# A change to a kernel

A Trainium2 kernel in raw Bass. Each change is traced through the code before it is run; then its result is given, and at the end why.

## The inputs

From the reference program:

~~~python
kernel_name = 'mk_decoder_preln_d1_seqx_r8_9c7a1d'
~~~

The reference program's inputs, by name, type and shape:

~~~text
x: float32 [4, 512, 128]
ctx_768: float32 [4, 32, 96]
L0_attn_W_q: float32 [128, 128]
L0_attn_W_dkv: float32 [128, 32]
L0_attn_W_uk: float32 [32, 128]
L0_attn_W_uv: float32 [32, 128]
L0_attn_W_o: float32 [128, 128]
L0_attn_ln_gamma: float32 [32]
L0_attn_ln_beta: float32 [32]
L0_xattn_Wq: float32 [128, 512]
L0_xattn_Wk: float32 [96, 512]
L0_xattn_Wv: float32 [96, 512]
L0_xattn_Wo: float32 [512, 128]
L0_xattn_bo: float32 [128]
L0_ffn_w_gate: float32 [352, 128]
L0_ffn_w_up: float32 [352, 128]
L0_ffn_w_down: float32 [128, 352]
~~~

## The kernel

This version passes the check below. Parts that the changes do not touch are left out, as marked.

~~~python
import concourse.bass as bass
from concourse import mybir
from contextlib import ExitStack
B, S, DM = 4, 512, 128
P = 128
NT = S // P
H, HD = 16, 8
LAT = 32
NG, GH = 4, 4
XH, XD, XK, CW = 8, 64, 32, 96
XI = XH * XD
FF = 352
BLK = 16
FFB = FF // BLK
WALL = 3 * P + 3 * P + FF
R = 4
RX = R + 1
G2 = 2
EPS = 1e-5
SCALE = float(HD) ** -0.5
XSCALE = float(XD) ** -0.5
ROUND = 1.5 * 2.0 ** 22
BIT_DOWN = 1.0 - 2.0 ** -24
NEG = -1.0e30
SPLIT = 6 * HD
Q_PARTS = [(0, 3), (0, 2), (0, 1)]
K_PARTS = [(0, 0, 0), (1, 1), (2,)]
OFF = [0, 512, 1024, 896]
MX_BANK, PV_BANK = 4, 7
NSLOT = B * NG
STAGGER = 2
LEAD = 6
LAST = (B - 1) * NT
SPACE = 2 * RX * P + R * (9 * P + 4 * XH * XK + 3 * FF + 3 * P)
MAX_STEPS = [((0, 3),), ((0, 4),), ((0, 5), (0, 6)), ((0, 7), (0, 8)), ((0, 9),), ((0, 10), (0, 11)), (), ((1, 0),),
             ((1, 1),), ((1, 2),)]
PAIR_STEPS = [((0, 2),), (), ((0, 3),), ((0, 4),), ((0, 5),), (), (), ((1, 0),), ((1, 1),), ()]
SCORE_STEPS = [0, 1, 3, 5, 6, 8]
MASK_STEPS = [4, 9]
HALF = 64
TWO_MINUS_ONES = -(1.0 + 0xBF80 * 2.0 ** -23)
MAX_PARTS, MAX_ROWS = 6, 7
WHEN = {"stats": (0, 0), "rstd": (0, 0), "xn": (0, 2), "xnT": (0, 3), "lat": (0, 4), "lat_stats": (0, 8),
# ... lines 44 to 47 left out
VALUES_IN = (1, 0)
def value_steps(n):
    if n < NSLOT - 2:
        return (5, 7, 8, 9, 9, 10, 11)
    return (2, 4, 5, 7, 8, 9, 9) if n < NSLOT - 1 else (0, 1, 2, 3, 3, 4, 4)
def value_work(n, u, steps):
    work = []
    for m in (n - 2, n - 1):
        if 0 <= m < NSLOT:
            work += [(m, i) for i in steps if 10 * (m + 1) + value_steps(m)[i] == 10 * n + u]
    return work
EARLY = 8
SET_UP = [(1, 1), (1, 4), (1, 8)]
MAX_UNITS = [(3, 0, 0, 1), (3, 1, 0, 1), (3, 0, 1, 1), (3, 1, 1, 1), (2, 0, 0, 1), (2, 1, 0, 1), (2, 0, 1, 1),
             (2, 1, 1, 1), (1, 0, 0, 2), (1, 1, 0, 2), (0, 0, 0, 2), (0, 1, 0, 2)]
def decoder_layer(nc, x, ctx_768, L0_attn_W_q, L0_attn_W_dkv, L0_attn_W_uk, L0_attn_W_uv, L0_attn_W_o,
# ... lines 64 to 66 left out
    ALU, ACT, AX = mybir.AluOpType, mybir.ActivationFunctionType, mybir.AxisListType
    parts_dram = nc.dram_tensor("parts_dram", (2, 6, H * HD, S), bf16).ap()
    ctx = ExitStack()
    with ctx:
        def sb(name, shape, dt=f32):
            return ctx.enter_context(nc.sbuf_tensor(name, shape, dt))
        def pb(name, cols=512, dt=f32):
            return ctx.enter_context(nc.psum_tensor(name, [P, cols], dt))
# ... lines 75 to 89 left out
        def early(shape):
            return carve("early", shape)
        def late(shape):
            return carve("late", shape)
        def sem(name):
            return ctx.enter_context(nc.semaphore(name))
# ... lines 96 to 101 left out
        wo = sb("wo", [P, DM])
# ... lines 103 to 125 left out
        ident = sb("ident", [P, P])
# ... lines 127 to 131 left out
        xin = sb("xin", [P, B, NT, DM])
# ... lines 133 to 158 left out
        attT = late([P, R, P])
        x1 = late([P, R, DM])
        x1b = late([P, RX, DM])
        stats2 = sb("stats2", [P, R, 6])
        mv2 = sb("mv2", [P, R, 2])
# ... lines 164 to 174 left out
        x2 = late([P, RX, DM])
        stats3 = sb("stats3", [P, R, 6])
        mv3 = sb("mv3", [P, R, 2])
# ... lines 178 to 192 left out
        outr = sb("outr", [P, NT, DM])
# ... lines 194 to 198 left out
        banks = misc + stp + mxp + [pvp]
        def bank_of(k, side):
            return side if k < LAST else 2 + k % NT
# ... lines 202 to 214 left out
        stored = [sem(f"stored{t}") for t in range(NT)]
        def wait(eng, name, value):
            if not isinstance(value, int):
                eng.wait_ge(s[name], value)
                eng.nop(nofuse=True)
            elif value > 0:
                eng.wait_ge(s[name], value)
        def blocks(ap):
            return ap.rearrange("p (a c) -> p a c", c=BLK)
        def spread(ap, n):
            return ap.unsqueeze(2).to_broadcast([P, ap.shape[1], n])
        def rope_sum(eng, ops, b, side):
            n = 2 * b + side
            wait(eng, "turned_d", n + 1)
            ops.tensor_tensor(roped[:, side, :], turned[:, side, 0, :], turned[:, side, 1, :], ALU.add)\
                .then_inc(s["roped_d"], 1)
        def part_rest(eng, ops, b, side):
            n = 2 * b + side
            wait(eng, "high_d", n + 1)
            ops.tensor_tensor(rest[:, side, :], roped[:, side, :], parts[:, side, 0, :], ALU.subtract)\
                .then_inc(s["rest_d"], 1)
        def part_low(eng, ops, b, side):
            n = 2 * b + side
            wait(eng, "mid_d", n + 1)
            ops.tensor_tensor(parts[:, side, 2, :], rest[:, side, :], parts[:, side, 1, :], ALU.subtract)\
                .then_inc(s["low_d"], 1)
        block = ctx.enter_context(nc.Block())
        def in_range(k):
            return 0 <= k < NSLOT
        def row_work(n, u):
            work = []
            for k in range(B * NT):
                first = 10 * (k + 5) if k < LAST else 10 * (LAST + 5) - LEAD + STAGGER * (k - LAST)
                at = 10 * n + u - first
                if 0 <= at < 40:
                    work.append(("abcd"[at // 10], k, at % 10))
            return sorted(work, key=lambda w: ("dcab".index(w[0]), w[1]))
        @block.sync
        def _(sp):
            def load_x(b):
                sp.dma_start(xin[:, b, :, :], x[b].rearrange("(t p) n -> p t n", p=P)).then_inc(x_loaded[b], 16)
            def store_parts(b, side):
# ... lines 257 to 260 left out
                for n, lot in enumerate((Q_PARTS, K_PARTS)[side]):
# ... lines 262 to 265 left out
                    else:
                        src = parts[:, side, n:n + 1, :].to_broadcast([P, width, S])
                    sp.dma_start(dst, src).then_inc(s["parts_stored" + str(side)], 16)
                    at += width
            def load_stacks(b, half):
                wait(sp, "st_mm", 6 * (NG * b - 2 + 2 * half))
                if b == 0:
                    wait(sp, "ones_ready", 2)
                for side, stack in ((0, qs), (1, ks)):
                    wait(sp, "parts_stored" + str(side), 48 * (b + 1))
                    src = parts_dram[side].rearrange("a (d h) n -> (a d) h n", h=H)
                    for r in range(2):
                        sp.dma_start(stack[HALF * r:HALF * r + SPLIT, 4 * half:4 * half + 4, :],
                                     src[:, 8 * half + r:8 * half + 8:2, :])\
                            .then_inc(s[("q_half", "k_half")[side] + str(half)], 16)
            def place_max(n):
                wait(sp, "nrows_d", n + 1)
                c = GH // 2 * (n % NG)
                for r in range(2):
                    sp.dma_start(qs[HALF * r + SPLIT:HALF * r + SPLIT + 2, c:c + GH // 2, :],
                                 nrows[GH * r:GH * r + GH, :]).then_inc(s["nrows_placed"], 16)
            def store(k):
                wait(sp, "outr_d", k + 1)
                b, t = k // NT, k % NT
                sp.dma_start(out0[b, t * P:(t + 1) * P, :], outr[:, t, :]).then_inc(stored[t], 16)
            load_x(0)
            sp.dma_start(wdkv[:, :], L0_attn_W_dkv).then_inc(s["attn_w_loaded"], 16)
# ... lines 293 to 296 left out
            for dst, src in ((context[:, :], ctx_768.rearrange("b k c -> (b k) c")), (xwq[:, :], L0_xattn_Wq),
                             (xwk[:, :], L0_xattn_Wk), (xwv[:, :], L0_xattn_Wv),
                             (xwo[:, :, :], L0_xattn_Wo.rearrange("(c p) n -> p c n", p=P)),
                             (bo[:, :], L0_xattn_bo.rearrange("(a n) -> a n", a=1).to_broadcast([P, DM]))):
                sp.dma_start(dst, src).then_inc(s["xattn_w_loaded"], 16)
            for at, src in ((0, L0_ffn_w_gate), (3 * P, L0_ffn_w_up)):
                sp.dma_start(wraw[:, at:at + 2 * P].rearrange("p (c k) -> p c k", c=2),
                             src[0:2 * P].rearrange("(c p) k -> p c k", p=P)).then_inc(s["ffn_w_loaded"], 16)
                sp.dma_start(wraw[0:FF - 2 * P, at + 2 * P:at + 3 * P], src[2 * P:FF]).then_inc(s["ffn_w_loaded"], 16)
            sp.dma_start(wraw[:, 6 * P:WALL], L0_ffn_w_down).then_inc(s["ffn_w_loaded"], 16)
            store_parts(0, 0)
# ... lines 308 to 325 left out
            for t in range(NT):
                sp.wait_ge(stored[t], 16 * B)
        @block.gpsimd
        def _(pool):
# ... lines 330 to 336 left out
            g.memset(causal[:, :], 0.0).then_inc(s["consts_ready"], 1)
            pool.wait_ge(s["consts_ready"], 1)
            for m in (ident, identb):
                g.affine_select(out=m[:, :], in_=m[:, :], compare_op=ALU.not_equal, fill=1.0, base=0,
# ... lines 341 to 343 left out
            g.memset(latT[:, :], 0.0).then_inc(s["consts_ready"], 1)
            def rstd_of(mv, var, rstd, name, sl, n):
                wait(pool, "mv" + name, n + 1)
                g.tensor_scalar(var[:, sl], mv[:, sl, 1], EPS, None, ALU.add).then_inc(s["var" + name], 1)
                wait(pool, "var" + name, n + 1)
                g.tensor_tensor(rstd[:, sl], var[:, sl], halfneg[:, sl], ALU.pow).then_inc(s["rstd" + name], 1)
            def mask_probs(n, pair):
                wait(pool, "probs_d", 6 * n + 3 * pair + 3)
                for j in range(NT):
                    m = probs[n % 2][:, 2 * pair:2 * pair + 2, OFF[j]:OFF[j] + P]
                    last = g.affine_select(out=m, in_=m, compare_op=ALU.is_ge, fill=0.0, base=0,
                                           pattern=[[0, 2], [1, P]], channel_multiplier=-1)
                last.then_inc(s["masked_d"], 1)
            def stage_a(k, u):
                r = k % R
                if u == 5:
                    rstd_of(mv2, var2, rstd2, "2_d", slice(r, r + 1), k)
                    wait(pool, "x1_d", k + 1)
                    wait(pool, "x2_d", k - RX + 1)
                    g.tensor_tensor(x1b[:, k % RX, :], x1[:, r, :], bo[:, :], ALU.add).then_inc(s["x1b_d"], 1)
            def stage_b(k, u):
                r = k % R
                if u == 4:
                    wait(pool, "xrden_d", k + 1)
                    wait(pool, "xprobT_mm", k - R + 1)
                    g.tensor_tensor(xprob[:, r, :].rearrange("p (h k) -> p h k", k=XK), xexp[:, r, :, :],
                                    spread(xrden[:, r, :], XK), ALU.mult).then_inc(s["xprob_d"], 1)
                if u == 7:
                    rstd_of(mv3, var3, rstd3, "3_d", slice(r, r + 1), k)
                if u == 9:
                    wait(pool, "recipx_d", k + 1)
                    wait(pool, "dqx_d", k - R + 1)
                    g.tensor_tensor(blocks(normx[:, r, :]), blocks(xn3[:, r, :]), spread(recipx[:, r, :], BLK),
                                    ALU.mult).then_inc(s["normx_d"], 1)
            def finish_fp4(norm, expo, scale, dst, sum_name, round_name, dq_name, n):
                wait(pool, sum_name, n + 1)
                g.tensor_tensor(norm, norm, expo, ALU.subtract).then_inc(s[round_name], 1)
                wait(pool, round_name, n + 1)
                g.tensor_tensor(blocks(dst), blocks(norm), spread(scale, BLK), ALU.mult).then_inc(s[dq_name], 1)
            def stage_c(k, u):
                r = k % R
                if u == 0:
                    wait(pool, "dqxT_mm", k - R + 1)
                    finish_fp4(normx[:, r, :], expx[:, r, :], scalex[:, r, :], dqx[:, r, :], "sumx_d", "roundx_d",
                               "dqx_d", k)
                if u == 7:
                    wait(pool, "reciph_d", k + 1)
                    g.tensor_tensor(blocks(tanh[:, r, :]), blocks(hid[:, r, :]), spread(reciph[:, r, :], BLK),
                                    ALU.mult).then_inc(s["normh_d"], 1)
                if u == 9:
                    finish_fp4(tanh[:, r, :], gated[:, r, :], scaleh[:, r, :], hid[:, r, :], "sumh_d", "roundh_d",
                               "dqh_d", k)
            def project(b, g_, u):
                if (g_, u) == WHEN["rstd"]:
                    rstd_of(mv1, var1, rstd1, "1_d", slice(0, NT), b)
                if (g_, u) == WHEN["lat_rstd"]:
                    rstd_of(mvl, varl, rstdl, "l_d", slice(0, NT), b)
                if (g_, u) == WHEN["sum0"]:
                    rope_sum(pool, g, b, 0)
                if (g_, u) == WHEN["rest0"]:
                    part_rest(pool, g, b, 0)
                if (g_, u) == WHEN["sum1"]:
                    rope_sum(pool, g, b, 1)
                if (g_, u) == WHEN["low0"]:
                    part_low(pool, g, b, 0)
                if (g_, u) == WHEN["rest1"]:
                    part_rest(pool, g, b, 1)
                if (g_, u) == WHEN["low1"]:
                    part_low(pool, g, b, 1)
            def weights():
                pool.wait_ge(s["w_recip"], 1)
                g.tensor_tensor(blocks(wnorm[:, :]), blocks(wraw[:, :]), spread(wrecip[:, :], BLK), ALU.mult)\
                    .then_inc(s["w_norm"], 1)
                finish_fp4(wnorm[:, :], wexp[:, :], wscale[:, :], wraw[:, :], "w_sum", "w_round", "w_dq", 0)
            project(0, *WHEN["rstd"])
            project(0, *WHEN["lat_rstd"])
            pool.wait_ge(s["latn_d"], 1)
            g.memset(kx[:, :, :, :], 0.0)
            g.memset(vx[:, :, :, :], 0.0).then_inc(s["cross_ready"], 1)
# ... lines 423 to 435 left out
        def _(act):
            def copy(dst, src, scale=1.0):
                return nc.scalar.activation(dst, src, ACT.Copy, scale=scale)
            for dst, src in ((gamma[:, :], L0_attn_ln_gamma.rearrange("(p a) -> p a", a=1)),
                             (beta[:, :], L0_attn_ln_beta.rearrange("(p a) -> p a", a=1)),
                             (cos[:, :], rope_cos), (sin[:, :], rope_sin), (wo[:, :], L0_attn_W_o)):
                act.dma_start(dst, src).then_inc(s["attn_w_loaded"], 16)
            def high_part(b, side):
                n = 2 * b + side
                wait(act, "roped_d", n + 1)
                wait(act, "parts_stored" + str(side), 48 * b)
                copy(parts[:, side, 0, :], roped[:, side, :]).then_inc(s["high_d"], 1)
            def mid_part(b, side):
                n = 2 * b + side
                wait(act, "rest_d", n + 1)
                copy(parts[:, side, 1, :], rest[:, side, :]).then_inc(s["mid_d"], 1)
            def project(b, g, u):
                if (g, u) == WHEN["xnT"]:
                    act.wait_ge(s["xnT_mm"], b + 1)
                    copy(xnT[:, :], misc[0][:, :]).then_inc(s["xnT_d"], 1)
                if (g, u) == WHEN["lat"]:
                    act.wait_ge(s["lat_mm"], b + 1)
                    wait(act, "latn_d", b)
                    copy(lat[:, :, :], misc[0][:, 0:NT * LAT].rearrange("p (t l) -> p t l", l=LAT))\
                        .then_inc(s["lat_d"], 1)
                if (g, u) == WHEN["latT"]:
                    act.wait_ge(s["latT_mm"], b + 1)
                    wait(act, "v_mm", b)
                    nc.scalar.activation(latT[0:LAT, :], misc[0][0:LAT, :], ACT.Identity, bias=beta[:, :],
                                         scale=gamma[:, :]).then_inc(s["latT_d"], 1)
                for side in range(2):
                    if (g, u) == WHEN[f"swap{side}"]:
                        act.wait_ge(s["cos_d"], 2 * b + side + 1)
                        wait(act, "low_d", 2 * b + side - 1)
                        copy(turned[0:P // 2, side, 1, :], banks[MX_BANK][P // 2:P, :])
                        copy(turned[P // 2:P, side, 1, :], banks[MX_BANK][0:P // 2, :]).then_inc(s["swapped_d"], 1)
                if (g, u) == WHEN["high0"]:
                    high_part(b, 0)
                if (g, u) == WHEN["mid0"]:
                    mid_part(b, 0)
                if (g, u) == WHEN["high1"]:
                    high_part(b, 1)
                if (g, u) == WHEN["mid1"]:
                    mid_part(b, 1)
            def values_in(b):
                act.wait_ge(s["v_mm"], b + 1)
                wait(act, "pv_mm", NG * b)
                copy(va[:, :, :, 0:HD], misc[0][:, :].rearrange("p (t h d) -> p t h d", t=NT, d=HD))\
                    .then_inc(s["va_d"], 1)
            def set_up(step):
                m = misc[(step + 1) % 2]
                act.wait_ge(s["set_mm"], step + 1)
                if step == 0:
                    copy(contextT[:, :], m[0:CW, 0:P]).then_inc(s["set_evac"], 1)
                elif step in (1, 2):
                    src = m[:, :].rearrange("p (c k) -> p c k", c=XI // P)
                    dst = (kx, vx)[step - 1]
                    copy(dst[0:XD, 0, :, :], src[0:XD])
                    copy(dst[XD:P, 1, :, :], src[XD:P]).then_inc(s["set_evac"], 1)
                elif step == 3:
                    copy(xwqT[:, :, :], m[:, :].rearrange("p (c k) -> p c k", c=XI // P)).then_inc(s["set_evac"], 1)
                elif step in (4, 5):
                    for i in range(4):
# ... lines 499 to 501 left out
                elif step in (6, 7):
                    copy(vwo[:, step - 6, :, :], m[:, :].rearrange("p (b n) -> p b n", b=B)).then_inc(s["set_evac"], 1)
                elif step in (8, 9):
                    copy(wguT[:, step - 8, :], m[:, 0:FF]).then_inc(s["set_evac"], 1)
                else:
                    copy(wdT[:, 0:2, :], m[:, 0:2 * P].rearrange("p (c n) -> p c n", c=2))
                    copy(wdT[0:FF - 2 * P, 2, :], m[0:FF - 2 * P, 2 * P:3 * P]).then_inc(s["set_evac"], 1)
            def exp_unit(n, u):
                act.wait_ge(s["st_mm"], 6 * n + u + 1)
                if u == 0:
                    wait(act, "pv_mm", n - 1)
                pair, k = u // 3, u % 3
                w = (512, 512, 256)[k]
                nc.scalar.activation(probs[n % 2][:, 2 * pair:2 * pair + 2, 512 * k:512 * k + w],
                                     st2[:, :].rearrange("p (h q) -> p h q", h=2)[:, :, 0:w], ACT.Exp, scale=SCALE)\
                    .then_inc(s["probs_d"], 1)
            def max_rows(n):
                act.wait_ge(s["nrows_mm"], n + 1)
                wait(act, "nrows_placed", 32 * n)
                copy(nrows[:, :], banks[MX_BANK + 2][0:2 * GH, 0:S // 2].bitcast(bf16)).then_inc(s["nrows_d"], 1)
            def values_out(n):
                act.wait_ge(s["pv_mm"], n + 1)
                wait(act, "oTT_mm", n - 1)
                copy(oT[:, n % G2, :], pvp[:, :]).then_inc(s["oT_d"], 1)
            def stage_a(k, u):
                r = k % R
                if u == 2:
                    act.wait_ge(s["attT_mm"], k + 1)
                    wait(act, "o_mm", k - R + 1)
                    copy(attT[:, r, :], banks[bank_of(k, 0)][:, 0:P]).then_inc(s["attT_d"], 1)
                if u == 9:
                    act.wait_ge(s["xn2T_mm"], k + 1)
                    wait(act, "sim_mm", k - R + 1)
                    copy(xn2T[:, r, :], banks[bank_of(k, 0)][:, 0:P]).then_inc(s["xn2T_d"], 1)
            def stage_b(k, u):
                r = k % R
                if u == 2:
                    act.wait_ge(s["xsh_d"], k + 1)
                    wait(act, "xprob_d", k - R + 1)
                    nc.scalar.activation(xexp[:, r, :, :], xsh[:, r, :, :], ACT.Exp).then_inc(s["xexp_d"], 1)
                if u == 5:
                    act.wait_ge(s["xprobT_mm"], k + 1)
                    wait(act, "xo_mm", k - R + 1)
                    copy(xprobT[:, r, :], banks[bank_of(k, 0)][:, 0:2 * P]).then_inc(s["xprobT_d"], 1)
            def stage_c(k, u):
                r = k % R
                if u == 3:
                    act.wait_ge(s["dqxT_mm"], k + 1)
                    wait(act, "up_mm", k - R + 1)
                    copy(dqxT[:, r, :], banks[bank_of(k, 1)][:, 0:P]).then_inc(s["dqxT_d"], 1)
                if u == 4:
                    act.wait_ge(s["gate_mm"], k + 1)
                    wait(act, "dqh_d", k - R + 1)
                    nc.scalar.activation(tanh[:, r, :], banks[bank_of(k, 1)][:, 0:FF], ACT.Tanh, scale=0.5)\
                        .then_inc(s["tanh_d"], 1)
            def stage_d(k, u):
                r = k % R
                if u == 1:
                    act.wait_ge(s["dqhT_mm"], k + 1)
                    wait(act, "down_mm", k - R + 1)
                    copy(dqhT[:, r, 0:2 * P], banks[bank_of(k, 1)][:, 0:2 * P])
                    copy(dqhT[0:FF - 2 * P, r, 2 * P:3 * P], banks[bank_of(k, 1)][0:FF - 2 * P, 2 * P:3 * P])\
                        .then_inc(s["dqhT_d"], 1)
            act.wait_ge(s["consts_ready"], 1)
            nc.scalar.activation(warm[:, :], halfneg[:, :], ACT.Exp)
            copy(ks[HALF + 32:P, :, :].rearrange("p c n -> p (c n)"),
                 halfneg[HALF + 32:P, 0:1].to_broadcast([32, H // 2 * S]), 2.0).then_inc(s["ones_ready"], 1)
            act.wait_ge(s["attn_w_loaded"], 16 * 9)
            act.wait_ge(s["consts_ready"], 2)
            for name in ("xnT", "lat", "swap0", "latT", "high0", "swap1", "mid0"):
# ... lines 572 to 600 left out
        def _(dve):
            v = nc.vector
            def row_stats(src, stats, mv, name, tiles, n, places=None):
                for t, at in zip(tiles, places or tiles):
                    last = v.bn_stats(stats[:, t, :], src[:, at, :])
                last.then_inc(s["stats" + name], 1)
                wait(dve, "stats" + name, n + 1)
                for t in tiles:
                    last = v.bn_aggr(mv[:, t, :], stats[:, t, :])
                last.then_inc(s["mv" + name], 1)
            def norm_rows(src, dst, mv, rstd, name, tiles, n, done, places=None):
                wait(dve, "rstd" + name, n + 1)
                for t, at in zip(tiles, places or tiles):
                    last = v.tensor_scalar(dst[:, t, :], src[:, at, :], mv[:, t, 0:1], rstd[:, t:t + 1],
                                           ALU.subtract, ALU.mult)
                last.then_inc(s[done], 1)
            def block_scale(src, scale, recip, max_name, scale_name, recip_name, n):
                v.tensor_reduce(scale, blocks(src), axis=AX.X, op=ALU.max, apply_absolute_value=True)\
                    .then_inc(s[max_name], 1)
                wait(dve, max_name, n + 1)
                v.tensor_scalar(scale, scale, 1.0 / 6.0, 1e-12, ALU.mult, ALU.max).then_inc(s[scale_name], 1)
                wait(dve, scale_name, n + 1)
                v.reciprocal(recip, scale).then_inc(s[recip_name], 1)
            def round_fp4(norm, expo, norm_name, exp_name, clamp_name, sum_name, n):
                wait(dve, norm_name, n + 1)
                v.tensor_scalar(expo.bitcast(i32), norm.bitcast(i32), 0x7F800000, None, ALU.bitwise_and)\
                    .then_inc(s[exp_name], 1)
                wait(dve, exp_name, n + 1)
                v.tensor_scalar(expo, expo, 1.0, ROUND, ALU.max, ALU.mult).then_inc(s[clamp_name], 1)
                wait(dve, clamp_name, n + 1)
                v.scalar_tensor_tensor(norm, norm, BIT_DOWN, expo, ALU.mult, ALU.add).then_inc(s[sum_name], 1)
            def turn_cos(b, side):
                n = 2 * b + side
                dve.wait_ge(s["rope_mm"], n + 1)
                wait(dve, "low_d", n - 1)
                v.tensor_tensor(turned[:, side, 0, :], banks[MX_BANK][:, :], cos[:, :], ALU.mult)\
                    .then_inc(s["cos_d"], 1)
            def turn_sin(b, side):
                n = 2 * b + side
                dve.wait_ge(s["swapped_d"], n + 1)
                v.tensor_tensor(turned[:, side, 1, :], turned[:, side, 1, :], sin[:, :], ALU.mult)\
                    .then_inc(s["turned_d"], 1)
            def project(b, g, u):
                if (g, u) == WHEN["stats"]:
                    dve.wait_ge(x_loaded[b], 16)
                    row_stats(xin[:, b], stats1, mv1, "1_d", range(NT), b)
                if (g, u) == WHEN["xn"]:
                    wait(dve, "xnT_mm", b)
                    norm_rows(xin[:, b], xn, mv1, rstd1, "1_d", range(NT), b, "xn_d")
                if (g, u) == WHEN["lat_stats"]:
                    dve.wait_ge(s["lat_d"], b + 1)
                    row_stats(lat, statsl, mvl, "l_d", range(NT), b)
                if (g, u) == WHEN["latn"]:
                    wait(dve, "latT_mm", b)
                    norm_rows(lat, latn, mvl, rstdl, "l_d", range(NT), b, "latn_d")
                for side in range(2):
                    if (g, u) == WHEN[f"cos{side}"]:
                        turn_cos(b, side)
                    if (g, u) == WHEN[f"sin{side}"]:
                        turn_sin(b, side)
            def sorted_weights():
                for dst, src in ((wq, wq_in), (wuk, wuk_in)):
                    last = v.tensor_copy(dst[:, :].rearrange("p (d h) -> p d h", d=HD),
                                         src[:, :].rearrange("p (h d) -> p d h", d=HD))
                last.then_inc(s["w_sorted"], 1)
            def weights():
                dve.wait_ge(s["ffn_w_loaded"], 16 * 5)
                block_scale(wraw[:, :], wscale[:, :], wrecip[:, :], "w_max", "w_scale", "w_recip", 0)
                round_fp4(wnorm[:, :], wexp[:, :], "w_norm", "w_exp", "w_clamp", "w_sum", 0)
            def max_unit(n, m):
                dve.wait_ge(s["mx_mm"], 12 * n + m + 1)
                if m == 0:
                    wait(dve, "nlow_d", n)
                i, r, c, k = MAX_UNITS[m]
                w = P * (i + 1)
                wait(dve, "rmax_d", 12 * n + m - 1)
                for e in range(k):
                    last = v.tensor_tensor_reduce(out=summed[:, m % 2, e * w:(e + 1) * w],
                                                  in0=mxp[m % 3][:, e * w:(e + 1) * w], in1=causal[:, S - w:S],
                                                  scale=1.0, scalar=NEG, op0=ALU.add, op1=ALU.max,
                                                  accum_out=rmax[:, i, r, c + e:c + e + 1])
                last.then_inc(s["rmax_d"], 1)
            def max_parts(n):
                dve.wait_ge(s["rmax_d"], 12 * (n + 1))
                wait(dve, "nrows_mm", n)
                v.tensor_copy(nparts[:, :, :, 0, :], rmax[:, :, :, :]).then_inc(s["nhigh_d"], 1)
                dve.wait_ge(s["nhigh_d"], n + 1)
                v.tensor_tensor(nparts[:, :, :, 1, :], rmax[:, :, :, :], nparts[:, :, :, 0, :], ALU.subtract)\
                    .then_inc(s["nlow_d"], 1)
            def normalise(n):
                b, g = n // NG, n % NG
                dve.wait_ge(s["oTT_mm"], n + 1)
                o = pvp[:, :].rearrange("p (t h c) -> p t h c", t=NT, c=32)
                v.reciprocal(rsum[:, n % G2, :].rearrange("p (t h) -> p t h", t=NT), o[:, :, :, HD])\
                    .then_inc(s["rsum_d"], 1)
                dve.wait_ge(s["rsum_d"], n + 1)
                wait(dve, "attT_mm", NT * (b - 1))
                total = rsum[:, n % G2, :].rearrange("p (t h) -> p t h", t=NT).unsqueeze(3)
                v.tensor_tensor(att[:, b % G2, :, GH * g:GH * g + GH, :], o[:, :, :, 0:HD],
                                total.to_broadcast([P, NT, GH, HD]), ALU.mult).then_inc(s["att_d"], 1)
            def stage_a(k, u):
                r = k % R
                if u == 4:
                    dve.wait_ge(s["o_mm"], k + 1)
                    wait(dve, "x1b_d", k - R + 1)
                    v.tensor_tensor(x1[:, r, :], banks[bank_of(k, 0)][:, 0:DM], xin[:, k // NT, k % NT, :], ALU.add)\
                        .then_inc(s["x1_d"], 1)
                    dve.wait_ge(s["x1_d"], k + 1)
                    row_stats(x1, stats2, mv2, "2_d", [r], k)
                if u == 7:
                    wait(dve, "xn2T_mm", k - R + 1)
                    norm_rows(x1, xn2, mv2, rstd2, "2_d", [r], k, "xn2_d")
            def stage_b(k, u):
                r = k % R
                if u == 1:
                    dve.wait_ge(s["sim_mm"], k + 1)
                    sim = banks[bank_of(k, 0)][:, 0:XH * XK].rearrange("p (h k) -> p h k", k=XK)
                    v.tensor_reduce(xmax[:, r, :], sim, axis=AX.X, op=ALU.max).then_inc(s["xmax_d"], 1)
                    dve.wait_ge(s["xmax_d"], k + 1)
                    wait(dve, "xexp_d", k - R + 1)
                    v.tensor_tensor(xsh[:, r, :, :], sim, spread(xmax[:, r, :], XK), ALU.subtract)\
                        .then_inc(s["xsh_d"], 1)
                if u == 3:
                    dve.wait_ge(s["xexp_d"], k + 1)
                    v.tensor_reduce(xden[:, r, :], xexp[:, r, :, :], axis=AX.X, op=ALU.add).then_inc(s["xden_d"], 1)
                    dve.wait_ge(s["xden_d"], k + 1)
                    wait(dve, "xprob_d", k - R + 1)
                    v.reciprocal(xrden[:, r, :], xden[:, r, :]).then_inc(s["xrden_d"], 1)
                if u == 7:
                    dve.wait_ge(s["xo_mm"], k + 1)
                    dve.wait_ge(s["x1b_d"], k + 1)
                    wait(dve, "outr_d", k - RX + 1)
                    v.tensor_tensor(x2[:, k % RX, :], banks[bank_of(k, 0)][:, 0:DM], x1b[:, k % RX, :], ALU.add).then_inc(s["x2_d"], 1)
                    dve.wait_ge(s["x2_d"], k + 1)
                    row_stats(x2, stats3, mv3, "3_d", [r], k, [k % RX])
                if u == 9:
                    wait(dve, "normx_d", k - R + 1)
                    norm_rows(x2, xn3, mv3, rstd3, "3_d", [r], k, "xn3_d", [k % RX])
                    wait(dve, "xn3_d", k + 1)
                    wait(dve, "dqx_d", k - R + 1)
                    block_scale(xn3[:, r, :], scalex[:, r, :], recipx[:, r, :], "maxx_d", "scalex_d", "recipx_d", k)
            def stage_c(k, u):
                r = k % R
                if u == 0:
                    wait(dve, "roundx_d", k - R + 1)
                    round_fp4(normx[:, r, :], expx[:, r, :], "normx_d", "expx_d", "clampx_d", "sumx_d", k)
                if u == 5:
                    dve.wait_ge(s["tanh_d"], k + 1)
                    wait(dve, "roundh_d", k - R + 1)
                    v.scalar_tensor_tensor(gated[:, r, :], tanh[:, r, :], 1.0, banks[bank_of(k, 1)][:, 0:FF], ALU.add, ALU.mult)\
                        .then_inc(s["gated_d"], 1)
                if u == 6:
                    dve.wait_ge(s["up_mm"], k + 1)
                    wait(dve, "dqhT_mm", k - R + 1)
                    v.scalar_tensor_tensor(hid[:, r, :], gated[:, r, :], 0.5, banks[bank_of(k, 1)][:, 0:FF], ALU.mult, ALU.mult)\
                        .then_inc(s["hid_d"], 1)
                    dve.wait_ge(s["hid_d"], k + 1)
                    wait(dve, "dqh_d", k - R + 1)
                    block_scale(hid[:, r, :], scaleh[:, r, :], reciph[:, r, :], "maxh_d", "scaleh_d", "reciph_d", k)
                if u == 8:
                    round_fp4(tanh[:, r, :], gated[:, r, :], "normh_d", "exph_d", "clamph_d", "sumh_d", k)
            def stage_d(k, u):
                if u == 2:
                    dve.wait_ge(s["down_mm"], k + 1)
                    if k >= NT:
                        dve.wait_ge(stored[k % NT], 16 * (k // NT))
                    v.tensor_tensor(outr[:, k % NT, :], banks[bank_of(k, 1)][:, 0:DM], x2[:, k % RX, :], ALU.add)\
                        .then_inc(s["outr_d"], 1)
            v.memset(ks[32:HALF, :, :].rearrange("p c n -> p (c n)").bitcast(f32), TWO_MINUS_ONES)                .then_inc(s["ones_ready"], 1)
            project(0, *WHEN["stats"])
            project(0, *WHEN["xn"])
            v.memset(va[:, :, :, :], 0.0).then_inc(s["va_ready"], 1)
            dve.wait_ge(s["va_ready"], 1)
            v.memset(va[:, :, :, HD:HD + 1], 1.0).then_inc(s["va_ready"], 1)
# ... lines 775 to 786 left out
            weights()
            for m in range(12):
                max_unit(0, m)
            max_parts(0)
            for m in range(3):
                max_unit(1, m)
            stages = {"a": stage_a, "b": stage_b, "c": stage_c, "d": stage_d}
            for n in range(NSLOT + 5):
                b, g = n // NG, n % NG
                for u in range(10):
                    if u == MAX_PARTS and in_range(n + 1):
                        max_parts(n + 1)
                    for m, _ in value_work(n, u, (6,)):
                        normalise(m)
                    for stage, k, step in row_work(n, u):
                        stages[stage](k, step)
                    if b < B - 1:
                        project(b + 1, g, u)
                    for ahead, m in MAX_STEPS[u]:
                        if in_range(n + 1 + ahead):
                            max_unit(n + 1 + ahead, m)
        @block.tensor
        def _(pe):
            mm, tr = nc.tensor.matmul, nc.tensor.transpose
            reader = [None, None] + 2 * [("probs_d", 6 * NSLOT)] + 4 * [None]
            def claim(bank, name, count):
                if reader[bank]:
                    wait(pe, *reader[bank])
                reader[bank] = (name, count)
                return banks[bank]
            def project(b, g, u):
                if (g, u) == WHEN["xnT"]:
                    pe.wait_ge(s["xn_d"], b + 1)
                    m = claim(0, "xnT_d", b + 1)
                    for t in range(NT):
                        last = tr(m[:, t * P:(t + 1) * P], xn[:, t, :], ident[:, :])
                    last.then_inc(s["xnT_mm"], 1)
                if (g, u) == WHEN["lat"]:
                    pe.wait_ge(s["xnT_d"], b + 1)
                    m = claim(0, "lat_d", b + 1)
                    for t in range(NT):
                        last = mm(m[:, t * LAT:(t + 1) * LAT], xnT[:, t * P:(t + 1) * P], wdkv[:, :],
                                  start=True, stop=True)
                    last.then_inc(s["lat_mm"], 1)
                if (g, u) == WHEN["latT"]:
                    pe.wait_ge(s["latn_d"], b + 1)
                    m = claim(0, "latT_d", b + 1)
                    for t in range(NT):
                        last = tr(m[0:LAT, t * P:(t + 1) * P], latn[:, t, :], ident[:, :])
                    last.then_inc(s["latT_mm"], 1)
                for side in range(2):
                    if (g, u) == WHEN[f"cos{side}"]:
                        m = claim(MX_BANK, "swapped_d", 2 * b + side + 1)
                        if side == 1:
                            pe.wait_ge(s["latT_d"], b + 1)
                        mm(m[:, :], (wq, wuk)[side][:, :], (xnT, latT)[side][:, :], start=True, stop=True)\
                            .then_inc(s["rope_mm"], 1)
            def values_in(b):
                pe.wait_ge(s["latT_d"], b + 1)
                m = claim(0, "va_d", b + 1)
                for t in range(NT):
                    last = mm(m[:, t * P:(t + 1) * P], latT[:, t * P:(t + 1) * P], wuv[:, :], start=True, stop=True)
                last.then_inc(s["v_mm"], 1)
# ... lines 850 to 903 left out
            def max_rows(n):
                pe.wait_ge(s["nlow_d"], n + 1)
                m = claim(MX_BANK + 2, "nrows_d", n + 1)[0:2 * GH, 0:S // 2].bitcast(bf16)
                for t in range(NT):
                    last = tr(m[:, t * P:(t + 1) * P], nparts[:, t, :, :, :].rearrange("p r a h -> p (r a h)"),
                              identb[:, :])
                last.then_inc(s["nrows_mm"], 1)
            def score_unit(n, u):
                if u == 0:
                    pe.wait_ge(s["nrows_placed"], 32 * (n + 1))
                wait(pe, "probs_d", 6 * n + u)
                pair, k = u // 3, u % 3
                c = GH // 2 * (n % NG) + pair
                for j, at in (((0, 0),), ((1, 0), (3, 384)), ((2, 0),))[k]:
                    for r in range(2):
                        rows = slice(HALF * r, HALF * r + SPLIT + 2)
                        last = mm(stp[r][:, at:at + S - P * j], ks[rows, c, j * P:(j + 1) * P], qs[rows, c, j * P:S],
                                  start=True, stop=True)
                last.then_inc(s["st_mm"], 1)
            def values(n, j):
                if j == 0:
                    pe.wait_ge(s["masked_d"], 2 * (n + 1))
                    pe.wait_ge(s["va_d"], n // NG + 1)
                    claim(PV_BANK, "oT_d", n + 1)
                for i in range(GH):
                    last = mm(pvp[32 * i:32 * i + 32, j * P:S], va[:, j, GH * (n % NG) + i, :],
                              probs[n % 2][:, i, OFF[j]:OFF[j] + S - P * j], start=(j == 0), stop=(j == NT - 1),
                              tile_position=(0, 32 * i))
                if j == NT - 1:
                    last.then_inc(s["pv_mm"], 1)
            def values_turned(n):
                pe.wait_ge(s["oT_d"], n + 1)
                m = claim(PV_BANK, "att_d", n + 1)
                for t in range(NT):
                    last = tr(m[:, t * P:(t + 1) * P], oT[:, n % G2, t * P:(t + 1) * P], ident[:, :])
                last.then_inc(s["oTT_mm"], 1)
            def stage_a(k, u):
                r, b, t = k % R, k // NT, k % NT
                if u == 2:
                    pe.wait_ge(s["att_d"], NG * (b + 1))
                    m = claim(bank_of(k, 0), "attT_d", k + 1)
                    tr(m[:, 0:P], att[:, b % G2, t, :, :].rearrange("p h d -> p (h d)"), ident[:, :])\
                        .then_inc(s["attT_mm"], 1)
                if u == 4:
                    pe.wait_ge(s["attT_d"], k + 1)
                    m = claim(bank_of(k, 0), "x1_d", k + 1)
                    mm(m[:, 0:DM], attT[:, r, :], wo[:, :], start=True, stop=True).then_inc(s["o_mm"], 1)
                if u == 9:
                    pe.wait_ge(s["xn2_d"], k + 1)
                    m = claim(bank_of(k, 0), "xn2T_d", k + 1)
                    tr(m[:, 0:P], xn2[:, r, :], ident[:, :]).then_inc(s["xn2T_mm"], 1)
            def stage_b(k, u):
                r, b = k % R, k // NT
                if u == 1:
                    pe.wait_ge(s["xn2T_d"], k + 1)
                    m = claim(bank_of(k, 0), "xsh_d", k + 1)
                    mm(m[:, 0:XH * XK], xn2T[:, r, :], wqk[:, b, :, :].rearrange("p h k -> p (h k)"),
                       start=True, stop=True).then_inc(s["sim_mm"], 1)
                if u == 5:
                    pe.wait_ge(s["xprob_d"], k + 1)
                    m = claim(bank_of(k, 0), "xprobT_d", k + 1)
                    for c in range(2):
                        last = tr(m[:, c * P:(c + 1) * P], xprob[:, r, c * P:(c + 1) * P], ident[:, :])
                    last.then_inc(s["xprobT_mm"], 1)
                if u == 7:
                    pe.wait_ge(s["xprobT_d"], k + 1)
                    m = claim(bank_of(k, 0), "x2_d", k + 1)
                    for c in range(2):
                        last = mm(m[:, 0:DM], xprobT[:, r, c * P:(c + 1) * P], vwo[:, c, b, :],
                                  start=(c == 0), stop=(c == 1))
                    last.then_inc(s["xo_mm"], 1)
            def stage_c(k, u):
                r = k % R
                if u == 3:
                    pe.wait_ge(s["dqx_d"], k + 1)
                    m = claim(bank_of(k, 1), "dqxT_d", k + 1)
                    tr(m[:, 0:P], dqx[:, r, :], ident[:, :]).then_inc(s["dqxT_mm"], 1)
                if u == 4:
                    pe.wait_ge(s["dqxT_d"], k + 1)
                    m = claim(bank_of(k, 1), "gated_d", k + 1)
                    mm(m[:, 0:FF], dqxT[:, r, :], wguT[:, 0, :], start=True, stop=True).then_inc(s["gate_mm"], 1)
                if u == 6:
                    m = claim(bank_of(k, 1), "hid_d", k + 1)
                    mm(m[:, 0:FF], dqxT[:, r, :], wguT[:, 1, :], start=True, stop=True).then_inc(s["up_mm"], 1)
            def stage_d(k, u):
                if u == 1:
                    pe.wait_ge(s["dqh_d"], k + 1)
                    m = claim(bank_of(k, 1), "dqhT_d", k + 1)
                    for c in range(3):
                        w = min(P, FF - c * P)
                        last = tr(m[0:w, c * P:(c + 1) * P], hid[:, k % R, c * P:c * P + w], ident[:, :])
                    last.then_inc(s["dqhT_mm"], 1)
                if u == 2:
                    pe.wait_ge(s["dqhT_d"], k + 1)
                    m = claim(bank_of(k, 1), "outr_d", k + 1)
                    for c in range(3):
                        w = min(P, FF - c * P)
                        last = mm(m[:, 0:DM], dqhT[0:w, k % R, c * P:(c + 1) * P], wdT[0:w, c, :],
                                  start=(c == 0), stop=(c == 2))
                    last.then_inc(s["down_mm"], 1)
            pe.wait_ge(s["consts_ready"], 2)
            project(0, *WHEN["xnT"])
            pe.wait_ge(s["attn_w_loaded"], 16 * 9)
            project(0, *WHEN["lat"])
            pe.wait_ge(s["w_sorted"], 1)
# ... lines 1009 to 1042 left out
_INS = ['x', 'ctx_768', 'L0_attn_W_q', 'L0_attn_W_dkv', 'L0_attn_W_uk', 'L0_attn_W_uv', 'L0_attn_W_o',
        'L0_attn_ln_gamma', 'L0_attn_ln_beta', 'L0_xattn_Wq', 'L0_xattn_Wk', 'L0_xattn_Wv', 'L0_xattn_Wo',
        'L0_xattn_bo', 'L0_ffn_w_gate', 'L0_ffn_w_up', 'L0_ffn_w_down']
def rope_tables():
    import numpy as np
    half = HD // 2
    inv_freq = (np.float32(1.0) / np.power(np.float32(10000.0), np.arange(half, dtype=np.float32) / np.float32(half)))
    angles = np.arange(S, dtype=np.float32)[None, :] * inv_freq.astype(np.float32)[:, None]
    rows = np.arange(H * HD) // H % half
    sign = np.where(np.arange(H * HD) < H * half, -1, 1).astype(np.float32)[:, None]
    return np.cos(angles).astype(np.float32)[rows], sign * np.sin(angles).astype(np.float32)[rows]
def kernel(**inputs):
# ... lines 1055 to 1061 left out
    for name, a in [(n, inputs[n]) for n in _INS] + [("rope_cos", cos), ("rope_sin", sin)]:
        a = _np.ascontiguousarray(a)
        arrays[f"in_{name}"] = a
        args[name] = nc.dram_tensor(f"in_{name}", a.shape, _mybir.dt.from_np(a.dtype), kind="ExternalInput").ap()
    args["out0"] = nc.dram_tensor("out_0", (B, S, DM), _mybir.dt.float32, kind="ExternalOutput").ap()
# ... lines 1067 to 1070 left out
~~~

## The check

Each version is built for the chip and then run in the instruction-level simulator with its race detector on. The run must end, and the outputs must be finite and agree with the reference within bounds. A version can fail by a data race, a semaphore race, a deadlock, NaN or inf, wrong values, a read of memory that it has not written, or a refusal by the build. The simulator fills memory that was never written with NaN and refuses most reads of bytes that still belong to an earlier tile.

## Change 1, to the kernel above

~~~diff
--- before.py
+++ after.py
@@ -359,7 +359,7 @@
                 if u == 5:
                     rstd_of(mv2, var2, rstd2, "2_d", slice(r, r + 1), k)
                     wait(pool, "x1_d", k + 1)
-                    wait(pool, "x2_d", k - RX + 1)
+                    wait(pool, "xo_mm", k - RX + 1)
                     g.tensor_tensor(x1b[:, k % RX, :], x1[:, r, :], bo[:, :], ALU.add).then_inc(s["x1b_d"], 1)
             def stage_b(k, u):
                 r = k % R
@@ -529,6 +529,11 @@
                     act.wait_ge(s["attT_mm"], k + 1)
                     wait(act, "o_mm", k - R + 1)
                     copy(attT[:, r, :], banks[bank_of(k, 0)][:, 0:P]).then_inc(s["attT_d"], 1)
+                if u == 4:
+                    act.wait_ge(s["o_mm"], k + 1)
+                    wait(act, "x1b_d", k - R + 1)
+                    wait(act, "xn2_d", k - R + 1)
+                    copy(x1[:, r, :], banks[bank_of(k, 0)][:, 0:DM]).then_inc(s["x1_d"], 1)
                 if u == 9:
                     act.wait_ge(s["xn2T_mm"], k + 1)
                     wait(act, "sim_mm", k - R + 1)
@@ -543,6 +548,11 @@
                     act.wait_ge(s["xprobT_mm"], k + 1)
                     wait(act, "xo_mm", k - R + 1)
                     copy(xprobT[:, r, :], banks[bank_of(k, 0)][:, 0:2 * P]).then_inc(s["xprobT_d"], 1)
+                if u == 7:
+                    act.wait_ge(s["xo_mm"], k + 1)
+                    wait(act, "xn3_d", k - RX + 1)
+                    wait(act, "down_mm", k - RX + 1)
+                    copy(x2[:, k % RX, :], banks[bank_of(k, 0)][:, 0:DM]).then_inc(s["x2_d"], 1)
             def stage_c(k, u):
                 r = k % R
                 if u == 3:
@@ -562,6 +572,11 @@
                     copy(dqhT[:, r, 0:2 * P], banks[bank_of(k, 1)][:, 0:2 * P])
                     copy(dqhT[0:FF - 2 * P, r, 2 * P:3 * P], banks[bank_of(k, 1)][0:FF - 2 * P, 2 * P:3 * P])\
                         .then_inc(s["dqhT_d"], 1)
+                if u == 2:
+                    act.wait_ge(s["down_mm"], k + 1)
+                    if k >= NT:
+                        act.wait_ge(stored[k % NT], 16 * (k // NT))
+                    copy(outr[:, k % NT, :], banks[bank_of(k, 1)][:, 0:DM]).then_inc(s["outr_d"], 1)
             act.wait_ge(s["consts_ready"], 1)
             nc.scalar.activation(warm[:, :], halfneg[:, :], ACT.Exp)
             copy(ks[HALF + 32:P, :, :].rearrange("p c n -> p (c n)"),
@@ -608,6 +623,10 @@
                 for t in tiles:
                     last = v.bn_aggr(mv[:, t, :], stats[:, t, :])
                 last.then_inc(s["mv" + name], 1)
+            def psum_stats(src, stats, mv, name, r, n):
+                v.bn_stats(stats[:, r, :], src).then_inc(s["stats" + name], 1)
+                wait(dve, "stats" + name, n + 1)
+                v.bn_aggr(mv[:, r, :], stats[:, r, :]).then_inc(s["mv" + name], 1)
             def norm_rows(src, dst, mv, rstd, name, tiles, n, done, places=None):
                 wait(dve, "rstd" + name, n + 1)
                 for t, at in zip(tiles, places or tiles):
@@ -702,12 +721,9 @@
                 r = k % R
                 if u == 4:
                     dve.wait_ge(s["o_mm"], k + 1)
-                    wait(dve, "x1b_d", k - R + 1)
-                    v.tensor_tensor(x1[:, r, :], banks[bank_of(k, 0)][:, 0:DM], xin[:, k // NT, k % NT, :], ALU.add)\
-                        .then_inc(s["x1_d"], 1)
-                    dve.wait_ge(s["x1_d"], k + 1)
-                    row_stats(x1, stats2, mv2, "2_d", [r], k)
+                    psum_stats(banks[bank_of(k, 0)][:, 0:DM], stats2, mv2, "2_d", r, k)
                 if u == 7:
+                    wait(dve, "x1_d", k + 1)
                     wait(dve, "xn2T_mm", k - R + 1)
                     norm_rows(x1, xn2, mv2, rstd2, "2_d", [r], k, "xn2_d")
             def stage_b(k, u):
@@ -728,12 +744,9 @@
                     v.reciprocal(xrden[:, r, :], xden[:, r, :]).then_inc(s["xrden_d"], 1)
                 if u == 7:
                     dve.wait_ge(s["xo_mm"], k + 1)
-                    dve.wait_ge(s["x1b_d"], k + 1)
-                    wait(dve, "outr_d", k - RX + 1)
-                    v.tensor_tensor(x2[:, k % RX, :], banks[bank_of(k, 0)][:, 0:DM], x1b[:, k % RX, :], ALU.add).then_inc(s["x2_d"], 1)
-                    dve.wait_ge(s["x2_d"], k + 1)
-                    row_stats(x2, stats3, mv3, "3_d", [r], k, [k % RX])
+                    psum_stats(banks[bank_of(k, 0)][:, 0:DM], stats3, mv3, "3_d", r, k)
                 if u == 9:
+                    wait(dve, "x2_d", k + 1)
                     wait(dve, "normx_d", k - R + 1)
                     norm_rows(x2, xn3, mv3, rstd3, "3_d", [r], k, "xn3_d", [k % RX])
                     wait(dve, "xn3_d", k + 1)
@@ -759,13 +772,6 @@
                     block_scale(hid[:, r, :], scaleh[:, r, :], reciph[:, r, :], "maxh_d", "scaleh_d", "reciph_d", k)
                 if u == 8:
                     round_fp4(tanh[:, r, :], gated[:, r, :], "normh_d", "exph_d", "clamph_d", "sumh_d", k)
-            def stage_d(k, u):
-                if u == 2:
-                    dve.wait_ge(s["down_mm"], k + 1)
-                    if k >= NT:
-                        dve.wait_ge(stored[k % NT], 16 * (k // NT))
-                    v.tensor_tensor(outr[:, k % NT, :], banks[bank_of(k, 1)][:, 0:DM], x2[:, k % RX, :], ALU.add)\
-                        .then_inc(s["outr_d"], 1)
             v.memset(ks[32:HALF, :, :].rearrange("p c n -> p (c n)").bitcast(f32), TWO_MINUS_ONES)                .then_inc(s["ones_ready"], 1)
             project(0, *WHEN["stats"])
             project(0, *WHEN["xn"])
@@ -790,7 +796,7 @@
             max_parts(0)
             for m in range(3):
                 max_unit(1, m)
-            stages = {"a": stage_a, "b": stage_b, "c": stage_c, "d": stage_d}
+            stages = {"a": stage_a, "b": stage_b, "c": stage_c}
             for n in range(NSLOT + 5):
                 b, g = n // NG, n % NG
                 for u in range(10):
@@ -799,7 +805,8 @@
                     for m, _ in value_work(n, u, (6,)):
                         normalise(m)
                     for stage, k, step in row_work(n, u):
-                        stages[stage](k, step)
+                        if stage in stages:
+                            stages[stage](k, step)
                     if b < B - 1:
                         project(b + 1, g, u)
                     for ahead, m in MAX_STEPS[u]:
@@ -808,11 +815,11 @@
         @block.tensor
         def _(pe):
             mm, tr = nc.tensor.matmul, nc.tensor.transpose
-            reader = [None, None] + 2 * [("probs_d", 6 * NSLOT)] + 4 * [None]
-            def claim(bank, name, count):
-                if reader[bank]:
-                    wait(pe, *reader[bank])
-                reader[bank] = (name, count)
+            reader = [None, None] + 2 * [[("probs_d", 6 * NSLOT)]] + 4 * [None]
+            def claim(bank, name, count, other=None):
+                for r in reader[bank] or ():
+                    wait(pe, *r)
+                reader[bank] = [(name, count)] + ([(other, count)] if other else [])
                 return banks[bank]
             def project(b, g, u):
                 if (g, u) == WHEN["xnT"]:
@@ -946,8 +953,9 @@
                         .then_inc(s["attT_mm"], 1)
                 if u == 4:
                     pe.wait_ge(s["attT_d"], k + 1)
-                    m = claim(bank_of(k, 0), "x1_d", k + 1)
-                    mm(m[:, 0:DM], attT[:, r, :], wo[:, :], start=True, stop=True).then_inc(s["o_mm"], 1)
+                    m = claim(bank_of(k, 0), "x1_d", k + 1, "stats2_d")
+                    mm(m[:, 0:DM], ident[:, :], xin[:, b, t, :], start=True, stop=False)
+                    mm(m[:, 0:DM], attT[:, r, :], wo[:, :], start=False, stop=True).then_inc(s["o_mm"], 1)
                 if u == 9:
                     pe.wait_ge(s["xn2_d"], k + 1)
                     m = claim(bank_of(k, 0), "xn2T_d", k + 1)
@@ -967,10 +975,12 @@
                     last.then_inc(s["xprobT_mm"], 1)
                 if u == 7:
                     pe.wait_ge(s["xprobT_d"], k + 1)
-                    m = claim(bank_of(k, 0), "x2_d", k + 1)
+                    pe.wait_ge(s["x1b_d"], k + 1)
+                    m = claim(bank_of(k, 0), "x2_d", k + 1, "stats3_d")
+                    mm(m[:, 0:DM], ident[:, :], x1b[:, k % RX, :], start=True, stop=False)
                     for c in range(2):
                         last = mm(m[:, 0:DM], xprobT[:, r, c * P:(c + 1) * P], vwo[:, c, b, :],
-                                  start=(c == 0), stop=(c == 1))
+                                  start=False, stop=(c == 1))
                     last.then_inc(s["xo_mm"], 1)
             def stage_c(k, u):
                 r = k % R
@@ -996,10 +1006,11 @@
                 if u == 2:
                     pe.wait_ge(s["dqhT_d"], k + 1)
                     m = claim(bank_of(k, 1), "outr_d", k + 1)
+                    mm(m[:, 0:DM], ident[:, :], x2[:, k % RX, :], start=True, stop=False)
                     for c in range(3):
                         w = min(P, FF - c * P)
                         last = mm(m[:, 0:DM], dqhT[0:w, k % R, c * P:(c + 1) * P], wdT[0:w, c, :],
-                                  start=(c == 0), stop=(c == 2))
+                                  start=False, stop=(c == 2))
                     last.then_inc(s["down_mm"], 1)
             pe.wait_ge(s["consts_ready"], 2)
             project(0, *WHEN["xnT"])
~~~

### Trace

1. The diff, hunk by hunk.
- Pool `stage_a` u 5: the wait on `x2_d` becomes a wait on `xo_mm`, same count, before the write of `x1b[k % RX]`.
- ACT `stage_a` u 4: new copy of bank `bank_of(k, 0)` to `x1[r]`, increments `x1_d`.
- ACT `stage_b` u 7: new copy of the same bank to `x2[k % RX]`, increments `x2_d`.
- ACT `stage_d` u 2: new copy of `bank_of(k, 1)` to `outr`, increments `outr_d`.
- DVE: new `psum_stats`, reading the bank directly; the adds for x1 and x2 go, and `stage_d` goes; u 7 and u 9 gain waits on `x1_d` and `x2_d`; dispatch skips stage d.
- PE `claim`: holds a list of readers, with an optional second one.
- PE: three identity matmuls add `xin`, `x1b` and `x2` inside the accumulation groups.

2. Arithmetic and accumulation flags. `mm(m[:, 0:DM], ident[:, :], xin[:, b, t, :], start=True, stop=False)` gives ident.T @ xin, which is xin. The shapes are 128x128 for each operand and 128 fp32 columns out, within one bank. The next matmul has `start=False` and adds. For xo both c trips use `start=False` after one start, and for down all three do. The same columns are written by each member of the group, so no stale bit is met. All output rows are 128 partitions, so no quadrant is partial. The sums equal the old ones up to rounding.

3. Are the new PE operands written in time? `xin[b]` is read after `att_d >= NG * (b + 1)`, incremented by DVE, which waited on `x_loaded[b]` in `project`. `x1b` has the new line `pe.wait_ge(s["x1b_d"], k + 1)`. `x2[k % RX]` is covered through `x2_d`, the DVE norm, the normalisation chain, `dqh_d` and `dqhT_d >= k + 1`. Each of these closes by a chain of waits.

4. Removed DVE waits. The removed lines are `x1b_d, k - R + 1`, `x1_d`, `x1b_d, k + 1`, `outr_d, k - RX + 1`, `x2_d`, `down_mm` and `stored`. Is `mv2[r]` overwritten at k = 4 while Pool still reads row 0? DVE's u 7 of k = 0 waited `rstd2_d >= 1`, and Pool increments that after its read of `mv2` for `var2`. The same chain through `rstd3_d` protects `mv3` and `stats3`. `x1` now has ACT as writer: `x1b_d >= k - 3` covers the Pool read and `xn2_d >= k - 3` the DVE read, with R = 4. Those counts name row k - 4 exactly.

5. Buffers with RX = 5. At k = 5 ACT writes `x2[0]`, waiting on `xn3_d >= 1` and `down_mm >= 1`, the two readers of row 0. Pool writes `x1b[0]` after `xo_mm >= 1`, the last matmul of the group that read it, and matmuls complete in program order. The DVE read of `x1b` no longer exists. For `outr`, `stored[k % NT] >= 16 * (k // NT)` moves with its writer, and the store still waits on `outr_d`. Nothing is left uncovered here.

6. Could the new waits form a cycle? Stage times are 10 * (k + 5) up to k = 11, then 164, 166, 168, 170. For k = 15 ACT's `x2` copy falls at 187 and needs `down_mm` of row 10, at 182, and `xn3_d` of row 10, at 169. Its `x1` copy at 174 needs row 11's Pool step at 165 and DVE step at 167. Pool's `x1b` at 175 needs `xo_mm` of row 10, at 167. In the middle, k = 5: `x1b` at 105 needs `xo_mm` of row 0 at 67. First trips have non-positive counts and skip. All needed work of older rows lies in earlier units. The ACT dispatch loop is left out, so its order inside a unit, and whether it calls every step, cannot be read; the ACT stages `a`, `b` and `d` already exist there.

7. `claim` with two readers. After `o_mm` of k the entry is `[("x1_d", k + 1), ("stats2_d", k + 1)]`. The next claim of bank 0, whether `attT` of k + 1 or a projection, waits both, so PE never writes under either reader. `psum_stats` increments `"stats" + "2_d"`, which is `stats2_d`, once per row, and only from DVE. `x1_d`, `x2_d` and `outr_d` each have one incrementing engine, ACT. Banks 2 and 3 begin with a list of one tuple, which the loop takes. Some claims lie in left-out lines; three positional arguments still fit.

8. The two readers against each other. ACT:
`act.wait_ge(s["o_mm"], k + 1)`, then `copy(x1[:, r, :], banks[bank_of(k, 0)][:, 0:DM])`.
DVE: `dve.wait_ge(s["o_mm"], k + 1)`, then `v.bn_stats(stats[:, r, :], src)` with src the same `banks[bank_of(k, 0)][:, 0:DM]`.
For k = 0 both are released by `o_mm` reaching 1, on bank 0, all 128 partitions and the same 512 bytes. Does another wait order them? ACT's others are `x1b_d` and `xn2_d` at k - 3, skipped for k = 0 and naming old rows later. DVE has none before `bn_stats`. `x1_d` is awaited by DVE only at u 7, and `stats2_d` is awaited only by PE and DVE. So nothing orders the two.

9. Is that pair harmful, both being reads? As plain bytes no: neither changes anything. As bank accesses yes: the Trainium skill's PSUM page has every pairing of two different engines on one bank and quadrant raise `PSUM_COLLISION`, ScalarE read against VectorE read included, with readers getting wrong data. The pair is therefore a bank conflict on the chip, and the check counts a bank conflict as a race. Whether its detector counts two reads is not printed.

10. How do the printed unchanged lines treat two readers of one bank? `turn_cos` reads `banks[MX_BANK]` on DVE and increments `cos_d`; ACT's swap of the same bank first runs `act.wait_ge(s["cos_d"], ...)`. In `stage_c` the `gated` read on DVE waits `tanh_d`. Both pairs are ordered. They are no proof of the detector's rule, since `claim` with one reader also needs the chain, but they give no example of an unordered pair that passes.

11. The same pattern at u 7 of stage b: ACT's copy to `x2` and DVE's `bn_stats` into `stats3` both start on `xo_mm >= k + 1`. ACT's `xn3_d` and `down_mm` waits name row k - 5. This pair is unordered for all 16 rows too. At `stage_d` only ACT reads the bank, so that one is clean.

12. Legality. ACT and DVE may both read PSUM, and `bn_stats` over 128 fp32 writes six values to SBUF. Identity, `xin`, `x1b` and `x2` are fp32 in SBUF, so each identity matmul has matching operands. No new buffer is added.

13. Weighing. Waits, counts, values and progress all appear sound. The one finding is the ACT and DVE pair of step 8, met first at k = 0 and repeated for every row. It would start together on any schedule where both engines are idle at `o_mm`. The forecast is a bank conflict reported as a data race; the remaining doubt is whether two reads count for the detector, in which case the version would pass.

Verdict before the run: it fails with a data race (chance of passing: 41 in 100).

### Result

The version failed with a data race.

~~~text
PsumBankConflict: PSUM bank conflict (core 0): Activation READ(misc0) and the earlier DVE READ(misc0) both use PSUM bank 6, partitions 0-31, and nothing orders them: the earlier instruction is DVE instruction #332 and engine Activation is only synchronized with DVE instructions through #325.
Prior Instruction I-2343 : DVE BNStats wait:S[o_mm]>=1 out=[dt.float32@stats2_set:[[24, 128], [1, 6]]] in=[dt.float32@misc0_set:[[512, 128], [1, 128]]]  update:S[stats2_d]++1
Current Instruction I-1155 : ACT Activation wait:S[o_mm]>=1 out=[dt.float32@space_set+512:[[15744, 128], [1, 128]]] in=[dt.float32@misc0_set:[[512, 128], [1, 128]], 0, 1, 0] func=ActivationFunctionType.Copy  update:S[x1_d]++1
~~~

## Trying a fix

Step 8 found this fault. The message's `DVE BNStats` on `misc0` is its `psum_stats` read, and the ACT `Copy` its `x1` copy, both on `S[o_mm]>=1`. ACT knows DVE only through #325, not #332. Step 11's `xo_mm` pair needs the same ordering; ACT should await the statistics.

~~~diff
--- before.py
+++ after.py
@@ -534,4 +534,5 @@
                     wait(act, "x1b_d", k - R + 1)
                     wait(act, "xn2_d", k - R + 1)
+                    wait(act, "stats2_d", k + 1)
                     copy(x1[:, r, :], banks[bank_of(k, 0)][:, 0:DM]).then_inc(s["x1_d"], 1)
                 if u == 9:
@@ -552,4 +553,5 @@
                     act.wait_ge(s["xo_mm"], k + 1)
                     wait(act, "xn3_d", k - RX + 1)
+                    wait(act, "stats3_d", k + 1)
                     wait(act, "down_mm", k - RX + 1)
                     copy(x2[:, k % RX, :], banks[bank_of(k, 0)][:, 0:DM]).then_inc(s["x2_d"], 1)
~~~

Each `bn_stats` increments its semaphore once per row, so `k + 1` orders ACT's copy after that exact read. ACT also inherits DVE's earlier ordering before writing `x1` and `x2`. DVE waits for these copies only at later steps, so no cycle appears. The remaining risks are ACT's left-out dispatch order, a hidden race behind the first message, and fp4 rounding moved by the new summation order; they weigh less than the closed fault. Chance of passing: 85 in 100.

The patched version passed the check.

The run confirms that ordering both ACT copies behind DVE's statistics passes the check; it was not run on a chip. The patch cures the fault and keeps the change, giving up the overlap of each copy with its `bn_stats`. The two hunks were tried together, so neither is proven alone. No further place to mend shows: at `stage_d` only ACT reads the bank. The second reader in `claim` is now redundant.

## Why change 1 failed

The deciding rule is that two engines may not use one PSUM bank and quadrant unordered, reads included; the check applies it, and the Trainium skill's page "PSUM — Partial Sum Buffer" states it. In the original kernel only DVE read the results of `o_mm` and `xo_mm`, so one reader per `claim` was enough.

A chip can be harmed: that page measures overlapping ScalarE and VectorE reads as raising `PSUM_COLLISION`, with wrong data returned. This kernel on a chip: not run.

The trace in hindsight. The forecast was right. Step 8 decided it, and step 9 supplied the rule. One detail of step 7 is false: the next claim of that bank after `o_mm` of row k cannot be `attT` of row k + 1, since `xn2T` of row k claims it earlier, at u 9. For rows 1 to 11 `xprobT` of row k - 1 comes earlier still, at u 5, and rows 12 to 15 use a bank each. The conclusion stands, because every claim waits for the stored readers. The "bank 0" of steps 7 and 8 is the index in `banks`, not the PSUM bank number.

The result settles the doubt of steps 9, 10 and 13: two unordered reads count. The same pattern at u 7 in step 11 is a second instance, not reported by the failing run; the patched version orders it through `stats3_d`. Step 6 rested partly on the ACT dispatch loop, which is left out; the patched version ends with the same stage placement.

To carry over. When a change lets ScalarE and VectorE both access one PSUM bank and quadrant, even at different columns, check that waits, direct or through another engine, order one access after the other's completion. For two reads of a matmul result, a shared wait on the matmul, and a later matmul that waits for both, do not order the two reads.
